# A change to a kernel

A Trainium2 kernel in raw Bass. Each change is traced through the code before it is run; then its result is given, and at the end why.

## The inputs

From the reference program:

~~~python
kernel_name = 'mk_flamingo_gated_d1_seqx_r4_4e9aef'
~~~

The reference program's inputs, by name, type and shape:

~~~text
x: float32 [8, 256, 256]
ctx_1024: float32 [8, 256, 256]
g_xattn: float32 [1]
g_ffn: float32 [1]
L0_xattn_Wq: float32 [256, 256]
L0_xattn_bq: float32 [256]
L0_xattn_Wk: float32 [256, 256]
L0_xattn_bk: float32 [256]
L0_xattn_Wv: float32 [256, 256]
L0_xattn_bv: float32 [256]
L0_xattn_Wo: float32 [256, 256]
L0_xattn_bo: float32 [256]
L0_ffn_cn_w1: float32 [256, 256]
L0_ffn_cn_b1: float32 [256]
L0_ffn_cn_w2: float32 [256, 128]
L0_ffn_cn_b2: float32 [128]
L0_ffn_cn_w3: float32 [128, 64]
L0_ffn_cn_b3: float32 [64]
L0_ffn_cn_w4: float32 [64, 1]
L0_ffn_cn_b4: float32 [1]
L0_ffn_gc_w1: float32 [256, 128]
L0_ffn_gc_b1: float32 [128]
L0_ffn_gc_w2: float32 [128, 64]
L0_ffn_gc_b2: float32 [64]
L0_ffn_gc_w3: float32 [64, 1]
L0_ffn_gc_b3: float32 [1]
L0_ffn_adaptive_range: float32 [1]
~~~

## The kernel

This version passes the check below. Parts that the changes do not touch are left out, as marked.

~~~python
import concourse.bass as bass
from concourse import mybir
from contextlib import ExitStack
FP32 = mybir.dt.float32
F32R = mybir.dt.float32r
ALU = mybir.AluOpType
ACT = mybir.ActivationFunctionType
AX = mybir.AxisListType
P = 128
B, S, D = 8, 256, 256
H = 16
DK = D // H
C = D // P
TC = S // P
HC = H // C
G = H // 4
SLOT = 32
# ... lines 18 to 27 left out
TP = 2 * TC
# ... lines 29 to 32 left out
LAST = B + 1
TAIL = B + 2
class At:
    def __init__(self, base):
        self.base, self.u, self.ring = base, base % 2, base % RING
    def n(self):
        return self.base
    def back(self, n):
        return At(self.base - n)
    def count(self, per, more):
        return per * self.base + more
    def count_of_parity(self, per):
        return per * (self.base // 2 + 1)
    def count_stacked(self, o):
        uses = self.base // RING
        return STACKED * (uses + 1) + (16 * uses if o == 0 else 0)
class Step:
    def __init__(self, base):
        self.base = base
    def batch(self, stage):
        lag = LAG[stage]
        if not 0 <= self.base - lag < B:
            return None
        return At(self.base - lag)
# ... lines 57 to 59 left out
def build(nc, x, ctx_in, g_xattn, g_ffn, wq, bq, wk, bk, wv, bv, wo, bo,
          w1, b1, w2, b2, w3, b3, w4, b4, gw1, gb1, gw2, gb2, gw3, gb3, arange, out):
    with ExitStack() as stack:
        def sb(name, shape, dt=FP32):
            return stack.enter_context(nc.sbuf_tensor(name, shape, dt))
# ... lines 65 to 67 left out
        sb("stacks", [P, 2 * RING, HC, S])
        place = lambda name, i, shape, dt: nc.alloc_sbuf_tensor_at(name, shape, dt, offset=stacks_at + i * HC * S * 4)
        q_st = [place(f"q_st{u}", 2 * u, [P, HC, S], F32R) for u in range(RING)]
        k_st = [place(f"k_st{u}", 2 * u + 1, [P, HC, S], F32R) for u in range(RING)]
# ... lines 72 to 85 stand in the diff
        w3_sb = sb("w3_sb", [P, 64])
        w4_col = sb("w4_col", [P, 2])
        uv_hi = sb("uv_hi", [P, C, 2 * D], F32R)
        uv_lo = sb("uv_lo", [P, C, 2 * D], F32R)
# ... lines 90 to 102 left out
        tanh_g = sb("tanh_g", [P, 2])
        half_b = sb("half_b", [P, 2])
        sign = sb("sign", [P, 2])
        gain = sb("gain", [P, 3])
# ... lines 107 to 118 stand in the diff
        k_lo = sb("k_lo", [P, 2, C, S], F32R)
        v_sl = sb("v_sl", [P, 2, TC, H, SLOT])
# ... lines 121 to 127 stand in the diff
        x2n = sb("x2n", [P, TC, D])
        ot_hi, ot_lo = (sb(f"ot_{part}", [P, C, S], F32R) for part in ("hi", "lo"))
# ... lines 130 to 132 left out
        x2 = sb("x2", [P, B, TC, D])
        w_raw = x2[:, 0:4, :, :]
        mean_var_all = sb("mean_var_all", [P, B, TC, 2])
# ... lines 136 to 147 stand in the diff
              [x_in[:, k, :, :].rearrange("p t d -> p (t d)") for k in range(TP)]]
# ... lines 149 to 162 left out
        bank = [stack.enter_context(nc.psum_tensor(f"bank{i}", [P, 512], FP32)) for i in range(8)]
        st_bank, s1_bank, pv_bank, misc = bank[0:2], bank[2:4], bank[4], bank[5:8]
        l1_bank, uv_bank, l2_bank, gl_bank, l3_bank, l4_bank = bank[0:2], bank[2:4], bank[4], bank[5], bank[6], bank[7]
# ... lines 166 to 189 left out
        (ident_done, half_neg_done, params_in, gates_in, small_in, bias_in, w_tp_ready, w_t_copied, tanh_done,
         prep_done, gates_ready, w4_zeroed, ones_done, v_zeroed, v_ones, aggr_done, rstd_added, rstd_done, xn_done,
         c_tp_ready, ct_hi_done, x_tp_ready, x_t_copied,
         k_ready, k_hi_done, k_lo_done, q_ready, q_hi_done, q_lo_done, v_ready, v_done,
         s1_ready, s1_maxed, max_hi_done, max_parts_done, max_tp_ready, max_t_copied,
         st_ready, exp_done, pv_done, o_t_copied, o_tp_ready, rden_done, o_normed, o_nt_ready, o_nt_copied,
         xb_done, y_ready, x2_done, aggr2_done, rstd2_added, rstd2_done, x2n_done, x2_tp_ready,
# ... lines 197 to 243 stand in the diff
            return coef[:, b // 2, i, b % 2, t:t + 1]
        block = stack.enter_context(nc.Block())
        @block.sync
        def _(sp):
# ... lines 248 to 250 left out
            def load_context(at):
                if at.base >= 2:
                    sp.wait_ge(c_tp_ready, at.back(2).count(1, 1))
                sp.dma_start(c_in[:, at.u, :, :],
                             ctx_in[at.n(), :, :].rearrange("(t p) d -> p t d", p=P)).then_inc(c_loaded[at.u], 16)
            def stack_part(at, stack, i, part, o):
                sp.dma_start(stack[at.ring][i:P:PARTS, o * HC // 2:(o + 1) * HC // 2, :].bitcast(FP32),
                             part[:, at.u, o, :].bitcast(FP32)).then_inc(stacked[at.ring][o], 16)
            def stack_queries(at, blocks):
                if 0 in blocks:
                    if at.base < RING:
                        sp.wait_ge(q_zeroed[at.ring], HC if at.ring else 1)
                    else:
                        sp.wait_ge(st_ready, at.back(RING).count(16, 16))
                        sp.wait_ge(zeros_done, 1)
                        sp.dma_start(q_st[at.ring][MAX_ROWS[0]:P:GROUP_ROWS, :, :].bitcast(FP32), zeros[:, :].unsqueeze(1).to_broadcast([2, HC, S])).then_inc(stacked[at.ring][0], 16)
# ... lines 267 to 270 left out
                sp.wait_ge(q_lo_done, at.count(2, 1 + blocks[-1]))
                for o in blocks:
                    stack_part(at, q_st, 1, q_lo, o)
            def stack_keys(at, blocks):
# ... lines 275 to 281 left out
                sp.wait_ge(k_lo_done, at.count(2, 1 + blocks[-1]))
                for o in blocks:
                    stack_part(at, k_st, 2, k_lo, o)
            def store_max(at, half):
                if at.base == B - 2 and half == 0:
                    return
                sp.wait_ge(max_t_copied, at.count(2, half + 1))
# ... lines 289 to 350 left out
        def _(pool):
# ... lines 352 to 359 left out
            def load_small(pairs, done):
                for dst, src in pairs:
                    pool.dma_start(dst, src, allow_slow_non_contiguous=True).then_inc(done, 16)
# ... lines 363 to 366 left out
            def fill_values():
                nc.gpsimd.memset(v_sl[:, :, :, :, DK:SLOT].rearrange("p u t h e -> p (u t h) e"), 0.0).then_inc(v_zeroed, 1)
                pool.wait_ge(v_zeroed, 1)
                nc.gpsimd.memset(v_sl[:, :, :, :, DK:DK + 1].rearrange("p u t h e -> p (u t h) e"), 1.0).then_inc(v_ones, 1)
# ... lines 371 to 374 left out
            def low_second(i, full, hi, lo, done):
                for c in range(C):
                    pool.wait_ge(full_done[i], c + 1)
                    nc.gpsimd.tensor_tensor(lo[:, 1, c, :], full[:, c, :], hi[:, 1, c, :].bitcast(FP32), ALU.subtract).then_inc(done, 1)
# ... lines 379 to 416 left out
            def residual(d):
                pool.wait_ge(gates_ready, 1)
                if d.base >= 1:
                    pool.wait_ge(x2_done, d.count(1, 0))
                for t in range(TC):
                    nc.gpsimd.tensor_tensor(x_b[:, t, :], x_in[:, d.n(), t, :], bo_bc[:, :], ALU.add).then_inc(xb_done, 1)
# ... lines 423 to 491 left out
        def _(pe):
# ... lines 493 to 524 left out
            def project(psum, pairs, ready, blocks):
                for co in blocks:
                    product(psum[:, co * S:(co + 1) * S], [(w[:, co * P:(co + 1) * P], src) for src, w in pairs]).then_inc(ready, 1)
            def project_row(psum, pairs, ready, t):
                product(psum[:, t * D:(t + 1) * D], [(src[:, t * P:(t + 1) * P], w) for src, w in pairs]).then_inc(ready, 1)
# ... lines 530 to 533 left out
            def max_product(b, j, i, t):
                psum = max_psum(b, j, i)
# ... lines 536 to 545 left out
            def max_bank_free(b, j, n):
# ... lines 547 to 550 left out
                elif j == 1:
                    pe.wait_ge(q_lo_done, 2)
                    pe.wait_ge(k_lo_done, 2)
# ... lines 554 to 585 left out
            def times_values(c, j):
                g, t = j // 2, j % 2
                pe.wait_ge(exp_done, c.count(16, 2 * j + 2))
                if j == 0:
                    pe.wait_ge(v_done, c.count(1, 1))
                if j == 0 and c.base == 0:
                    pe.wait_ge(max_t_copied, 2)
                if j % 4 == 0 and (c.base > 0 or j):
# ... lines 594 to 600 stand in the diff
                times_values(c, j)
                times_values(c, j + 1)
# ... lines 603 to 611 stand in the diff
                                    ident[:, :]).then_inc(max_tp_ready, 1)
            def transpose_outputs(st, d, half):
                pe.wait_ge(o_t_copied, d.count(2, half + 1))
                psum = free_bank(pe, st, "o_a" if half == 0 else "o_b")
                for t in range(TC):
                    for i in range(2):
                        last = nc.tensor.transpose(psum[:, (2 * t + i) * P:(2 * t + i + 1) * P],
                                                   o_t[:, d.u, 2 * half + i, t * P:(t + 1) * P], ident[:, :])
                last.then_inc(o_tp_ready, 1)
            def products(p, k):
                n = TP * p + k
                if k == 0:
# ... lines 624 to 631 stand in the diff
                    pe.wait_ge(s1_maxed, 16 * B)
                elif n >= TP + 2:
                    pe.wait_ge(uv_done, n - 1)
# ... lines 635 to 641 left out
            def layer1(n):
                p = n % PAIRS
                if n < PAIRS:
                    pe.wait_ge(uv_done, TP * (p + 1))
                    src = lambda k: uv[p][k]
                else:
                    pe.wait_ge(mixed_done, n - PAIRS + 1)
                    src = lambda k: mixed[:, p, k, :]
# ... lines 650 to 666 left out
            def layer3(n):
                pe.wait_ge(g2_done, n + 1)
                if n == 0:
                    pe.wait_ge(state_ready, 2 * (B - 1))
                if n >= 1:
                    pe.wait_ge(g3_done, n)
                for half in range(2):
                    last = nc.tensor.matmul(l3_bank[64 * half:64 * (half + 1), 0:S], w3_sb[:, :],
                                            h2[n % 2][:, half * S:(half + 1) * S], start=True, stop=True)
# ... lines 676 to 681 stand in the diff
                    last = nc.tensor.matmul(l4_bank[:, 2 * t:2 * t + 2], h3[n % 2][:, t * P:(t + 1) * P], w4_col[:, :],
                                            start=True, stop=True)
                last.then_inc(l4_ready, 1)
            def output_bias():
                pe.wait_ge(bv_repeated, C)
                pe.wait_ge(w_lo_done, 3)
                product(misc[0][:, 0:D], [(x2n[:, ci, 0:P], part[:, ci, :].bitcast(FP32)) for part in (wo_hi, wo_lo) for ci in range(C)]
                        ).then_inc(wo_bv_ready, 1)
            def transpose_context(st, a):
                pe.wait_ge(c_loaded[a.u], a.count_of_parity(16))
                transposes(free_bank(pe, st, "c_t"), c_in[:, a.u, :, :], c_tp_ready)
            def transpose_x(st, a):
                pe.wait_ge(xn_done, a.count(1, 1))
                transposes(free_bank(pe, st, "x_t"), xn, x_tp_ready)
            def project_k(st, a, blocks=range(C)):
                pe.wait_ge(ct_lo_done, a.count(1, 1))
                psum = free_bank(pe, st, "k") if blocks[0] == 0 else projected(a, "k", 1)
                project(psum, times_kv((ct_hi[:, a.u, :, :], ct_lo[:, a.u, :, :]), 0), k_ready, blocks)
            def project_q(st, a, blocks=range(C)):
                pe.wait_ge(x_t_copied, a.count(1, 1))
                psum = free_bank(pe, st, "q") if blocks[0] == 0 else projected(a, "q", 1)
                project(psum, times_q(x_t), q_ready, blocks)
            def project_v(st, b, t):
# ... lines 705 to 711 stand in the diff
                transposes(free_bank(pe, st, "o_nt"), o_n, o_nt_ready)
            def project_y(st, d):
                pe.wait_ge(ot_lo_done, d.count(1, 1))
# ... lines 715 to 762 stand in the diff
                        if j == 1:
                            project_q(Step(0), At(1))
                        if j == 2:
                            project_k(Step(0), At(1))
# ... lines 767 to 776 left out
                        if j == 7:
# ... lines 778 to 789 stand in the diff
            transpose_weight(1, weight_bank[1])
# ... lines 791 to 801 left out
            transpose_weight(3, weight_bank[3])
# ... lines 803 to 809 stand in the diff
            transpose_outputs(tail, last, 1)
# ... lines 811 to 822 left out
            pe.wait_ge(x2_done, B)
            transposes(misc[0], x2n, x2_tp_ready)
            layer2(2)
            pe.wait_ge(state_ready, 2 * B)
# ... lines 827 to 854 left out
        def _(act):
            for i, w in ((1, wk), (0, wq)):
                for c in range(C):
                    act.dma_start(w_raw[:, i, c, :], w.rearrange("(o h c r) i -> o c r h i", o=C, c=C, r=DK)[c]).then_inc(weight_in[i], 16)
            def copy_weight(i, psum):
                w = W_ORDER[i]
                act.wait_ge(w_tp_ready, i + 1)
                nc.scalar.copy(weight_columns(wkv_hi, w) if w in (1, 2) else flat(wo_hi), psum[:, :]).then_inc(w_t_copied, 1)
            def split_hi(p):
                act.wait_ge(state_ready, 2 * (2 * p + 2))
                if p < 2:
                    for last in (B - 3, B - 2, B - 1):
                        for o in range(C):
                            act.wait_ge(stacked[last % RING][o], At(last).count_stacked(o))
                else:
                    act.wait_ge(uv_ready, TP * (p - 1))
                for ci in range(C):
                    nc.scalar.copy(x_hi[p % 2][ci], state[:, 2 * p:2 * p + 2, ci, :]).then_inc(x_hi_done, 1)
            def copy_uv(p, k):
                act.wait_ge(uv_ready, TP * p + k + 1)
                nc.scalar.copy(uv[p][k], uv_psum(TP * p + k)[:, :]).then_inc(uv_done, 1)
# ... lines 876 to 894 left out
            def gelu3(n):
# ... lines 896 to 898 left out
                nc.scalar.activation(h3[n % 2], l3_bank[:, 0:S], ACT.Gelu, bias=b3_sb[:, :]).then_inc(g3_done, 1)
# ... lines 900 to 904 left out
            def tanh_z(n):
                act.wait_ge(l4_ready, n + 1)
                nc.scalar.activation(tz[:, n, :, :].rearrange("p h t -> p t h"),
                                     l4_bank[:, 0:2 * TC].rearrange("p (t h) -> p t h", h=2), ACT.Tanh,
# ... lines 909 to 918 stand in the diff
                act.wait_ge(k_ones[0], 1)
# ... lines 920 to 923 left out
            def copy_full(i, dst, psum):
                for c in range(C):
                    nc.scalar.activation(dst[:, c, :], psum[:, c * S:(c + 1) * S], ACT.Identity,
                                         bias=bqk[:, i, c:c + 1]).then_inc(full_done[i], 1)
            def split_k(a, blocks=range(C)):
                project_hi(a, 1, k_hi, k_ready, k_hi_done, "k", blocks)
            def copy_max(at, half, use):
                act.wait_ge(max_tp_ready, at.count(2, half + 1))
                if at.base >= 1:
                    act.wait_ge(max_stored[half], at.count(MAX_STORED, 0))
                nc.scalar.copy(max_t[half][:, :], max_bank(at, use)[0:2 * HC * TC, 0:P]).then_inc(max_t_copied, 1)
                if at.base == B - 2 and half == 0:
                    act.wait_ge(max_t_copied, at.count(2, 1))
                    for i in range(2):
                        act.dma_start(q_st[at.ring][MAX_ROWS[i]:P:GROUP_ROWS, 0:HC // 2, :].bitcast(FP32),
                                      max_t[0][i * HC * TC:(i + 1) * HC * TC, :].bitcast(FP32)).then_inc(max_stored[0], 16)
            def copy_outputs(at, half):
                act.wait_ge(pv_done, at.count(8, 4 * half + 4))
# ... lines 942 to 953 stand in the diff
                for ci in range(C):
                    nc.scalar.activation(state[:, e.n(), ci, :], psum[:, ci * S:(ci + 1) * S], ACT.Identity,
                                         accum_out=sums[:, ci, e.n():e.n() + 1]).then_inc(state_ready, 1)
            def step(st):
                a, b, c, d, e = (st.batch(x) for x in STAGES)
                for j in range(8):
# ... lines 960 to 1006 stand in the diff
                            copy_values(b)
                            copy_max(b, 0, "max0")
                        if j == 5:
                            copy_context(a)
                        if j == 6:
                            split_q(a)
# ... lines 1013 to 1027 stand in the diff
                            copy_uv(2, j - 6)
                if st.base == 2:
                    act.wait_ge(gates_in, 16 * 6)
                    nc.scalar.activation(tanh_g[:, :], scal[:, 0:2], ACT.Tanh).then_inc(tanh_done, 1)
# ... lines 1032 to 1043 left out
            run_steps(step)
            last = At(B - 1)
# ... lines 1046 to 1052 stand in the diff
            copy_normed(last)
            gelu3(0)
# ... lines 1055 to 1064 left out
            nc.scalar.activation(gh1[:, :], gl_bank[:, 0:B], ACT.Gelu, bias=gb1_sb[:, :], scale=1.0 / S).then_inc(gl_done, 1)
# ... lines 1066 to 1096 left out
        def _(dve):
            nc.vector.memset(ones[:, :], 1.0).then_inc(ones_done, 1)
            nc.vector.memset(k_st[0][:, :, :].bitcast(FP32), 1.0).then_inc(k_ones[0], 1)
            def low_part(dst, psum, hi, hi_done, count, done):
                dve.wait_ge(hi_done, count)
                nc.vector.tensor_tensor(dst, psum, hi.bitcast(FP32), ALU.subtract).then_inc(done, 1)
            def weight_lo(i):
                w = W_ORDER[i]
                low_part(weight_columns(wkv_lo, w), weight_bank[i][:, :], weight_columns(wkv_hi, w), w_t_copied, i // 2 + 1, w_lo_done)
# ... lines 1106 to 1119 stand in the diff
            def prepare_signs():
# ... lines 1121 to 1130 left out
            def split_w1(j):
                if j == 0:
                    dve.wait_ge(params_in, 16 * 5)
                    dve.wait_ge(signs_done, 1)
                moved, ci = divmod(j % 4, C)
                cols = slice(moved * D, (moved + 1) * D)
                factor = (sign[:, 1 - ci:2 - ci] if moved else ones[:, 0:1])
                w1_rows = w1_sb[:, 1 - ci if moved else ci, :]
                if j < 4:
                    nc.vector.tensor_scalar(uv_hi[:, ci, cols], w1_rows, factor, None, ALU.mult).then_inc(w1_split, 1)
                else:
                    dve.wait_ge(w1_split, 4)
                    nc.vector.scalar_tensor_tensor(uv_lo[:, ci, cols], w1_rows, factor,
                                                   uv_hi[:, ci, cols].bitcast(FP32), ALU.mult, ALU.subtract
                                                   ).then_inc(w1_split, 1)
# ... lines 1146 to 1151 left out
            def split_max(at, half):
# ... lines 1153 to 1155 left out
                hi, lo = (max_parts[:, half, i, :, :, :].rearrange("p c h t -> p c (h t)") for i in range(2))
# ... lines 1157 to 1159 left out
                nc.vector.tensor_tensor(lo, nm, hi.bitcast(FP32), ALU.subtract).then_inc(max_parts_done, 1)
# ... lines 1161 to 1171 left out
            def residual_sum(d):
# ... lines 1173 to 1179 stand in the diff
            def output_statistics(d):
# ... lines 1181 to 1184 left out
            def project_lo(at, i, hi, lo, hi_done, done, use, blocks):
                for c in blocks:
                    dve.wait_ge(hi_done, at.count(2, blocks[-1] + 1))
                    nc.vector.scalar_tensor_tensor(lo[:, at.u, c, :], projected(at, use, c)[:, c * S:(c + 1) * S], bqk[:, i, c:c + 1],
# ... lines 1189 to 1195 stand in the diff
                if half == 0 and d.base >= 1:
                    dve.wait_ge(o_nt_ready, d.count(1, 0))
                nc.vector.tensor_tensor(o_n[:, :, half * P:(half + 1) * P].rearrange("p t (h e) -> p t h e", e=DK),
                                        src[:, :, :, 0:DK], rd.unsqueeze(3).to_broadcast([P, TC, HC, DK]),
                                        ALU.mult).then_inc(o_normed, 1)
            def split_lo(p):
                for ci in range(C):
                    dve.wait_ge(x_hi_done, 2 * p + ci + 1)
# ... lines 1204 to 1210 stand in the diff
                    dve.wait_ge(x_tp_ready, a.count(1, 0))
# ... lines 1212 to 1215 left out
            def low_q(a, blocks=range(C)):
                project_lo(a, 0, q_hi, q_lo, q_hi_done, q_lo_done, "q", blocks)
            def low_k(a, blocks=range(C)):
                project_lo(a, 1, k_hi, k_lo, k_hi_done, k_lo_done, "k", blocks)
            def step(st):
                a, b, c, d, e = (st.batch(x) for x in STAGES)
                for j in range(8):
                    if j == 0 and c:
                        split_max(c, 1)
                    if j == 4 and b:
# ... lines 1226 to 1233 stand in the diff
                        if j == 5:
                            input_statistics(At(3))
                        if j == 6:
                            split_context(a)
# ... lines 1238 to 1255 stand in the diff
                        low_k(a)
                    if j == 6 and d:
# ... lines 1258 to 1269 stand in the diff
                    if st.base == LAST and j == 5:
# ... lines 1271 to 1281 left out
            for o in range(C):
                low_q(At(0), (o,))
                low_k(At(0), (o,))
            weight_lo(2)
# ... lines 1286 to 1292 stand in the diff
            output_statistics(last)
# ... lines 1294 to 1309 left out
            def finish_tiles(tiles):
                for b, t in tiles:
                    if (b, t) in SCALED_BY_ACT:
                        dve.wait_ge(out_scaled, SCALED_BY_ACT.index((b, t)) + 1)
# ... lines 1314 to 1392 left out
~~~

## The check

Each version is built for the chip and then run in the instruction-level simulator with its race detector on. The run must end, and the outputs must be finite and agree with the reference within bounds. A version can fail by a data race, a semaphore race, a deadlock, NaN or inf, wrong values, a read of memory that it has not written, or a refusal by the build. The simulator fills memory that was never written with NaN and refuses most reads of bytes that still belong to an earlier tile.

## Change 1, to the kernel above

~~~diff
--- before.py
+++ after.py
@@ -72,14 +72,20 @@
         xr = place("xr", 0, [P, B, TC, D], FP32)
         mixed = place("mixed", 2, [P, PAIRS, TP, D], FP32)
         tw = place("tw", 4, [P, B, TC, D], FP32)
-        uv_2 = sb("uv_2", [P, TP, 2 * D])
+        rooms_at = -(-nc.sbuf_base // 32) * 32
+        sb("rooms", [P, 10, 2 * D])
+        room = lambda name, i, shape, dt: nc.alloc_sbuf_tensor_at(name, shape, dt, offset=rooms_at + i * 2 * D * 4)
+        wkv_hi, wkv_lo = (room(f"wkv_{part}", 2 * i, [P, 2, C, D], F32R) for i, part in enumerate(("hi", "lo")))
+        ct_hi, ct_lo = (room(f"ct_{part}", 4 + 2 * i, [P, 2, C, S], F32R) for i, part in enumerate(("hi", "lo")))
+        wq_t = room("wq_t", 8, [P, C, D], FP32)
+        x_t = room("x_t", 9, [P, C, S], FP32)
+        uv_2 = room("uv_2", 0, [P, TP, 2 * D], FP32)
+        uv_0 = [room(f"uv_0{k}", i, [P, 2 * D], FP32) for k, i in enumerate((4, 6, 8, 9))]
         ident = sb("ident", [P, P])
         ones = sb("ones", [P, P])
         zeros = sb("zeros", [2, S])
         half_neg = sb("half_neg", [P, TC])
         eps = sb("eps", [P, TC])
-        wkv_hi, wkv_lo = (sb(f"wkv_{part}", [P, 2, C, D], F32R) for part in ("hi", "lo"))
-        wq_t = sb("wq_t", [P, C, D])
         wo_hi, wo_lo = (sb(f"wo_{part}", [P, C, D], F32R) for part in ("hi", "lo"))
         w1_sb = sb("w1_sb", [P, C, D])
         w2_sb = sb("w2_sb", [P, C, P])
@@ -107,12 +113,10 @@
         x_in = sb("x_in", [P, B, TC, D])
         c_in = sb("c_in", [P, 2, TC, D])
         xn = sb("xn", [P, TC, D])
-        x_t = sb("x_t", [P, C, S])
         stats = sb("stats", [P, TC, 6])
         mean_var = sb("mean_var", [P, TC, 2])
         var_eps = sb("var_eps", [P, TC])
         rstd = sb("rstd", [P, TC])
-        ct_hi, ct_lo = (sb(f"ct_{part}", [P, 2, C, S], F32R) for part in ("hi", "lo"))
         q_hi = sb("q_hi", [P, 2, C, S], F32R)
         q_lo = sb("q_lo", [P, 2, C, S], F32R)
         k_hi = sb("k_hi", [P, 2, C, S], F32R)
@@ -121,7 +125,7 @@
         neg_max = sb("neg_max", [P, 2, C, HC // 2, TC])
         max_parts = sb("max_parts", [P, 2, 2, C, HC // 2, TC], F32R)
         max_t = [sb(f"max_t{half}", [2 * HC * TC, P], F32R) for half in range(2)]
-        probs = sb("probs", [P, 4, 4, S])
+        probs = sb("probs", [P, 8, 4, S])
         o_t = sb("o_t", [P, 2, G, S])
         o_n = sb("o_n", [P, TC, D])
         x_b = sb("x_b", [P, TC, D])
@@ -136,12 +140,11 @@
         mean_all = mean_var_all[:, :, :, 0]
         rstd_all = sb("rstd_all", [P, B, TC])
         state = x_in
-        uv_0 = sb("uv_0", [P, TP, 2 * D])
         sums = sb("sums", [P, C, B])
         h1 = [v_sl[:, u, :, :, :].rearrange("p t h e -> p t (h e)") for u in range(2)]
         h2 = [probs[:, 0, 2 * u:2 * u + 2, :].rearrange("p a s -> p (a s)") for u in range(2)]
         h3 = [probs[:, 1, u, :] for u in range(2)]
-        uv = [[uv_0[:, k, :] for k in range(TP)],
+        uv = [[uv_0[k][:, :] for k in range(TP)],
               [c_in[:, 0, :, :].rearrange("p t d -> p (t d)"), c_in[:, 1, :, :].rearrange("p t d -> p (t d)"),
                xn[:, :, :].rearrange("p t d -> p (t d)"), o_t[:, 0, 0:2, :].rearrange("p g s -> p (g s)")],
               [uv_2[:, k, :] for k in range(TP)],
@@ -197,47 +200,69 @@
          state_ready, l1_ready, g1_done, l2_ready, g2_done, l3_ready, g3_done, l4_ready, tanh_z_done, coup_done,
          x_hi_done, x_parts_done, uv_ready, uv_done, mixed_done, xr_done, tw_done, gl_ready, gl_done, base_done,
           signs_done, w_lo_done, ct_lo_done, bv_repeated, wo_bv_ready, wo_bv_added, out_scaled, coefficients_done, w1_split, ot_lo_done) = [sem_of[n] for n in names]
-        USES = [
-            [("o_a", "D", o_normed, 2, 1), ("o_b", "D", o_normed, 2, 2), ("o_nt", "D", ot_lo_done, 1, 1), ("y", "D", x2_done, 1, 1)],
-            [("max1", "C", max_t_copied, 2, 2), ("v", "B", v_done, 1, 1), ("c_t", "A", ct_lo_done, 1, 1),
-             ("k", "A", k_lo_done, 2, 2), ("x2_t", "E", state_ready, 2, 2)],
+        FIRST_USES = [
+            [],
+            [("v", "B", v_done, 1, 1), ("c_t", "A", ct_lo_done, 1, 1), ("k", "A", k_lo_done, 2, 2)],
             [("x_t", "A", x_t_copied, 1, 1), ("max0", "B", max_t_copied, 2, 1), ("q", "A", q_lo_done, 2, 2)],
         ]
-        def bank_of(use):
-            return next(m for m in range(3) if any(u[0] == use for u in USES[m]))
+        USES = [
+            [("max1", "C", max_t_copied, 2, 2), ("o_b", "D", o_normed, 2, 2), ("o_nt", "D", ot_lo_done, 1, 1),
+             ("max0", "B", max_t_copied, 2, 1), ("o_a", "C", o_normed, 2, 1)],
+            [("c_t", "A", ct_lo_done, 1, 1), ("k", "A", k_lo_done, 2, 2), ("x_t", "A", x_t_copied, 1, 1)],
+            [("v", "B", v_done, 1, 1), ("x2_t", "E", state_ready, 2, 2), ("y", "D", x2_done, 1, 1), ("q", "A", q_lo_done, 2, 2)],
+        ]
+        TURNS = {(2, "c_t"): (k_lo_done, 2 * 3), (2, "v"): (q_lo_done, 2 * 3), (2, "max0"): (v_done, 2),
+                 (2, "q"): (max_t_copied, 3), (2, "o_a"): (wo_bv_added, 1), (TAIL, "x2_t"): (uv_done, TP), (TAIL, "y"): (ot_lo_done, B)}
+        def bank_for(use, at):
+            n = at.base
+            if use == "max1":
+                return pv_bank if n == 0 else misc[0]
+            if use == "max0":
+                return misc[2] if n < 2 else misc[0]
+            if use == "x_t":
+                return misc[2] if n < 3 else misc[1]
+            if use == "v":
+                return misc[1] if n == 0 else misc[2]
+            if use == "y":
+                return misc[2] if n < B - 1 else misc[0]
+            if use == "x2_t":
+                return misc[2] if n < B - 2 else misc[1]
+            return {"o_a": misc[0], "o_b": misc[0], "o_nt": misc[0], "c_t": misc[1], "k": misc[1], "q": misc[2]}[use]
         def free_bank(pe, st, use):
-            m = bank_of(use)
-            order = USES[m]
+            turn = TURNS.get((st.base, use))
+            m, order = next((m, order) for m, order in enumerate(FIRST_USES if st.base < 2 else USES) if any(u[0] == use for u in order))
             i = [u[0] for u in order].index(use)
-            for back in range(1, 3 * len(order)):
+            if turn is not None:
+                pe.wait_ge(turn[0], turn[1])
+            for back in range(1, 3 * len(order) if turn is None else 0):
                 name, stage, signal, per, more = order[(i - back) % len(order)]
                 at = Step(st.base + (i - back) // len(order)).batch(stage)
-                if at is not None and at.base == 0 and name == "max1":
+                if at is None or name == "max1" and at.base == 0:
                     continue
-                if at is not None and at.base == 1 and name in "qk":
+                if at.base == 1 and name in "qk":
                     pe.wait_ge(full_done["qk".index(name)], C)
                     break
-                if at is not None:
-                    pe.wait_ge(signal, at.count(per, more))
-                    break
-            return misc[m]
+                pe.wait_ge(signal, at.count(per, more))
+                break
+            return bank_for(use, order_batch(st, use))
+        def order_batch(st, use):
+            return next(st.batch(u[1]) for order in USES for u in order if u[0] == use)
         def max_bank(at, use):
-            if use == "max1" and at.base == 0:
-                return pv_bank
-            return misc[1] if use == "max0" and at.base == B - 1 else misc[bank_of(use)]
+            return bank_for(use, at)
         def projected(at, use, c):
-            return st_bank["qk".index(use)] if at.base == 0 and c == 1 else misc[bank_of(use)]
+            return st_bank["qk".index(use)] if at.base == 0 and c == 1 else bank_for(use, at)
         def max_psum(b, j, i):
             return st_bank[i] if b.base == 0 and j % 2 else s1_bank[i]
         def uv_psum(n):
-            return misc[2] if n < TP else uv_bank[n % 2]
+            return misc[1] if n < TP else uv_bank[n % 2]
         weight_bank = [pv_bank, misc[0], pv_bank, misc[0]]
         def flat(x):
             return x[:, :, :].rearrange("p c n -> p (c n)")
         def weight_columns(part, w):
             return part[:, w // 2, :, :].rearrange("p c n -> p (c n)")
         W_ORDER = (1, 0, 2, 3)
-        FIRST_PRODUCTS = (2, 3, 4, 7)
+        FIRST_PRODUCTS = (2, 3, 6, 7)
+        SECOND_PRODUCTS = (1, 2, 3, 5)
         SCALED_BY_ACT = ((2, 0), (2, 1), (5, 0), (5, 1), (4, 1), (6, 0), (6, 1), (7, 0), (7, 1))
         ON_POOL = (4, 0)
         def factor(b, i, t):
@@ -594,7 +619,7 @@
                     pe.wait_ge(o_t_copied, c.count(2, j // 4))
                 for i in range(4):
                     last = nc.tensor.matmul(pv_bank[SLOT * i:SLOT * (i + 1), g % 2 * S:(g % 2 + 1) * S],
-                                            v_sl[:, c.u, t, 4 * g + i, :], probs[:, j % 4, 2 * (i % 2) + i // 2, :],
+                                            v_sl[:, c.u, t, 4 * g + i, :], probs[:, j, 2 * (i % 2) + i // 2, :],
                                             start=(t == 0), stop=(t == TC - 1))
                 last.then_inc(pv_done, 1)
             def times_value_pair(c, j):
@@ -603,9 +628,7 @@
             def transpose_max(st, at, half, use):
                 pe.wait_ge(max_parts_done, at.count(2, half + 1))
                 psum = max_bank(at, use)
-                if use == "max0" and at.base == B - 1:
-                    pe.wait_ge(v_done, B)
-                elif use == "max0" or at.base > 0:
+                if use == "max0" or at.base > 0:
                     free_bank(pe, st, use)
                 nc.tensor.transpose(psum[0:2 * HC * TC, 0:P],
                                     max_parts[:, half, :, :, :, :].bitcast(FP32).rearrange("p a c h t -> p (a c h t)"),
@@ -624,8 +647,7 @@
                     pe.wait_ge(x_parts_done, 2 * (p + 1))
                 if n == 0:
                     pe.wait_ge(w1_split, 8)
-                    pe.wait_ge(q_lo_done, 2 * B)
-                    pe.wait_ge(max_t_copied, 2 * (B - 2) + 1)
+                    pe.wait_ge(x_t_copied, B)
                 elif n < TP:
                     pe.wait_ge(uv_done, n)
                 elif n == TP:
@@ -676,6 +698,8 @@
                 last.then_inc(l3_ready, 1)
             def layer4(n):
                 pe.wait_ge(g3_done, n + 1)
+                if n == 0:
+                    pe.wait_ge(x2_done, B - 1)
                 if n >= 1:
                     pe.wait_ge(tanh_z_done, n)
                 for t in range(TC):
@@ -705,7 +729,7 @@
                 if b.base == 0:
                     pe.wait_ge(w_t_copied, 2)
                     pe.wait_ge(w_lo_done, 2)
-                psum = free_bank(pe, st, "v") if t == 0 else misc[bank_of("v")]
+                psum = free_bank(pe, st, "v") if t == 0 else bank_for("v", b)
                 project_row(psum, times_kv((ct_hi[:, b.u, :, :], ct_lo[:, b.u, :, :]), 1), v_ready, t)
             def transpose_normed(st, d):
                 pe.wait_ge(o_normed, d.count(2, 2))
@@ -715,48 +739,49 @@
                 project_rows(free_bank(pe, st, "y"), times_o((ot_hi, ot_lo)), y_ready)
             def transpose_state(st, e):
                 pe.wait_ge(x2n_done, e.count(1, 1))
-                if e.base == B - 4:
-                    pe.wait_ge(max_t_copied, 2 * (B - 1) + 1)
                 transposes(free_bank(pe, st, "x2_t"), x2n, x2_tp_ready)
             def step(st):
                 a, b, c, d, e = (st.batch(x) for x in STAGES)
                 for j in range(8):
                     scores(b, c, j)
                     if j == 0 and d:
+                        times_value_pair(d, 4)
                         times_value_pair(d, 6)
-                    if j in (2, 4, 6) and c:
-                        times_value_pair(c, j - 2)
-                    if j == 0:
-                        if d:
-                            if d.base == 0:
-                                pe.wait_ge(wo_bv_added, 1)
-                            transpose_outputs(st, d, 0)
+                    if j == 4 and c:
+                        times_value_pair(c, 0)
+                        times_value_pair(c, 2)
+                    if j == 6 and st.base == LAST:
+                        times_value_pair(c, 4)
+                    if j == 1:
                         if c:
                             transpose_max(st, c, 1, "max1")
-                    if j == 1:
                         if b and st.base > 1:
                             project_v(st, b, 0)
                             project_v(st, b, 1)
+                        if a and st.base > 1:
+                            transpose_context(st, a)
+                    if j == 2:
                         if d:
                             transpose_outputs(st, d, 1)
-                    if j == 2 and st.base == LAST:
-                        transpose_state(st, e)
-                    if j == 2 and a and st.base > 1:
-                        transpose_context(st, a)
+                        if e:
+                            transpose_state(st, e)
                     if j == 3:
                         if d:
                             transpose_normed(st, d)
                         if a and st.base > 1:
-                            transpose_x(st, a)
-                    if j == 4:
+                            project_k(st, a)
+                    if j == 5:
                         if b and st.base > 1:
                             transpose_max(st, b, 0, "max0")
+                        if d:
+                            project_y(st, d)
+                        if st.base == 2:
+                            output_bias()
+                    if j == 6:
+                        if c:
+                            transpose_outputs(st, c, 0)
                         if a and st.base > 1:
-                            project_k(st, a)
-                    if j == 5 and d:
-                        project_y(st, d)
-                    if j == 6 and e and st.base < LAST:
-                        transpose_state(st, e)
+                            transpose_x(st, a)
                     if j == 7 and a and st.base > 1:
                         project_q(st, a)
                     if st.base == 1:
@@ -778,12 +803,10 @@
                             project_k(st, a)
                     if st.base == B and j in FIRST_PRODUCTS:
                         products(0, FIRST_PRODUCTS.index(j))
-                    if st.base == LAST and 1 <= j < 1 + TP:
-                        products(1, j - 1)
+                    if st.base == LAST and j in SECOND_PRODUCTS:
+                        products(1, SECOND_PRODUCTS.index(j))
                     if st.base == LAST and j >= 6:
                         products(2, j - 6)
-                if st.base == 2:
-                    output_bias()
             for _ in range(WARM):
                 nc.tensor.transpose(misc[1][:, 0:P], ident[:, :], ident[:, :])
             transpose_weight(0, weight_bank[0])
@@ -803,7 +826,6 @@
             run_steps(step)
             tail, last = Step(TAIL), At(B - 1)
             times_value_pair(last, 6)
-            transpose_outputs(tail, last, 0)
             layer1(0)
             transpose_state(tail, At(B - 2))
             products(2, 2)
@@ -909,10 +931,10 @@
                                      bias=half_b[:, 0:1], scale=0.5).then_inc(tanh_z_done, 1)
             def copy_context(a):
                 act.wait_ge(c_tp_ready, a.count(1, 1))
-                nc.scalar.copy(ct_hi[:, a.u, :, :].rearrange("p c s -> p (c s)"), misc[bank_of("c_t")][:, :]).then_inc(ct_hi_done, 1)
+                nc.scalar.copy(ct_hi[:, a.u, :, :].rearrange("p c s -> p (c s)"), bank_for("c_t", a)[:, :]).then_inc(ct_hi_done, 1)
             def copy_x_t(a):
                 act.wait_ge(x_tp_ready, a.count(1, 1))
-                nc.scalar.copy(x_t[:, :, :].rearrange("p c s -> p (c s)"), misc[bank_of("x_t")][:, :]).then_inc(x_t_copied, 1)
+                nc.scalar.copy(x_t[:, :, :].rearrange("p c s -> p (c s)"), bank_for("x_t", a)[:, :]).then_inc(x_t_copied, 1)
             def split_q(a, blocks=range(C)):
                 project_hi(a, 0, q_hi, q_ready, q_hi_done, "q", blocks)
             def stack_first_keys():
@@ -942,12 +964,12 @@
                 nc.scalar.copy(o_t[:, at.u, 2 * half:2 * half + 2, :].rearrange("p g s -> p (g s)"), pv_bank[:, :]).then_inc(o_t_copied, 1)
             def copy_normed(d):
                 act.wait_ge(o_nt_ready, d.count(1, 1))
-                nc.scalar.copy(flat(ot_hi), misc[bank_of("o_nt")][:, :]).then_inc(o_nt_copied, 1)
+                nc.scalar.copy(flat(ot_hi), misc[0][:, :]).then_inc(o_nt_copied, 1)
             def copy_values(b):
                 act.wait_ge(v_ready, b.count(2, 2))
                 if b.base == 0:
                     act.wait_ge(v_ones, 1)
-                nc.scalar.copy(v_sl[:, b.u, :, :, 0:DK], misc[bank_of("v")][:, :].rearrange("p (t h e) -> p t h e", t=TC, e=DK)
+                nc.scalar.copy(v_sl[:, b.u, :, :, 0:DK], bank_for("v", b)[:, :].rearrange("p (t h e) -> p t h e", t=TC, e=DK)
                                ).then_inc(v_done, 1)
             def copy_state(e, psum):
                 act.wait_ge(x2_tp_ready, e.count(1, 1))
@@ -960,47 +982,46 @@
                     if c:
                         for i in range(2):
                             act.wait_ge(st_ready, c.count(16, 2 * j + i + 1))
-                            if i == 0 and (c.base > 0 or j >= 4):
-                                act.wait_ge(pv_done, c.count(8, j - 3))
+                            if i == 0 and c.base > 0:
+                                act.wait_ge(pv_done, c.count(8, j - 7))
                             e_row = 1 - i
-                            nc.scalar.activation(probs[:, j % 4, 2 * e_row:2 * e_row + 2, :].rearrange("p i s -> p (i s)"),
+                            nc.scalar.activation(probs[:, j, 2 * e_row:2 * e_row + 2, :].rearrange("p i s -> p (i s)"),
                                                  st_bank[e_row][:, :], ACT.Exp, scale=DK ** -0.5).then_inc(exp_done, 1)
                     if j == 0:
                         if d:
                             copy_outputs(d, 1)
+                    if j == 1:
                         if c:
                             copy_max(c, 1, "max1")
-                    if j == 1:
                         if b and st.base > 1:
                             copy_values(b)
-                    if j == 2 and st.base == LAST:
-                        copy_state(e, misc[bank_of("x2_t")])
                     if j == 2 and a and st.base > 1:
                         copy_context(a)
                     if j == 3:
                         if d:
                             copy_normed(d)
                         if a and st.base > 1:
-                            copy_x_t(a)
+                            split_k(a)
                     if j == 4:
+                        if e:
+                            copy_state(e, bank_for("x2_t", e))
                         if c:
                             copy_outputs(c, 0)
-                        if b and st.base > 1:
-                            copy_max(b, 0, "max0")
-                        if a and st.base > 1:
-                            split_k(a)
-                    if j == 7:
-                        if e and st.base < LAST:
-                            copy_state(e, misc[bank_of("x2_t")])
-                        if a and st.base > 1:
-                            split_q(a)
+                    if j == 5 and b and st.base > 1:
+                        copy_max(b, 0, "max0")
+                    if j == 6 and a and st.base > 1:
+                        copy_x_t(a)
+                    if j == 7 and a and st.base > 1:
+                        split_q(a)
+                    if j == 7 and st.base == B - 1:
+                        split_hi(0)
                     if st.base == 1:
                         if j == 1:
                             split_q(At(1))
-                            copy_full(0, o_n, misc[bank_of("q")])
+                            copy_full(0, o_n, bank_for("q", At(1)))
                         if j == 2:
                             split_k(At(1))
-                            copy_full(1, x_b, misc[bank_of("k")])
+                            copy_full(1, x_b, bank_for("k", At(1)))
                         if j == 3:
                             copy_x_t(a)
                         if j == 4:
@@ -1013,15 +1034,13 @@
                         if j == 7:
                             split_k(a)
                     if st.base == B:
-                        if j == 1:
-                            split_hi(0)
                         if j in FIRST_PRODUCTS:
                             copy_uv(0, FIRST_PRODUCTS.index(j))
                         if j == 5:
                             split_hi(1)
                     if st.base == LAST:
-                        if 1 <= j < 1 + TP:
-                            copy_uv(1, j - 1)
+                        if j in SECOND_PRODUCTS:
+                            copy_uv(1, SECOND_PRODUCTS.index(j))
                         if j == 5:
                             split_hi(2)
                         if j >= 6:
@@ -1046,7 +1065,7 @@
             copy_outputs(last, 1)
             act.wait_ge(prep_done, 1)
             gelu1(0)
-            copy_state(At(B - 2), misc[bank_of("x2_t")])
+            copy_state(At(B - 2), bank_for("x2_t", At(B - 2)))
             copy_uv(2, 2)
             gelu1(1)
             gelu2(0)
@@ -1106,14 +1125,15 @@
             def output_weight_lo():
                 low_part(flat(wo_lo), weight_bank[3][:, :], flat(wo_hi), w_t_copied, 3, w_lo_done)
             def split_normed(d):
-                low_part(flat(ot_lo), misc[bank_of("o_nt")][:, :], flat(ot_hi), o_nt_copied, d.count(1, 1), ot_lo_done)
+                low_part(flat(ot_lo), misc[0][:, :], flat(ot_hi), o_nt_copied, d.count(1, 1), ot_lo_done)
             def copy_query_weight():
                 dve.wait_ge(w_tp_ready, 2)
                 nc.vector.tensor_copy(flat(wq_t), weight_bank[1][:, :]).then_inc(wq_copied, 1)
-            def prepare_gates():
+            def add_output_bias():
                 dve.wait_ge(wo_bv_ready, 1)
                 dve.wait_ge(gates_in, 16 * 6)
                 nc.vector.tensor_tensor(bo_bc[:, :], bo_bc[:, :], misc[0][:, 0:D], ALU.add).then_inc(wo_bv_added, 1)
+            def prepare_gates():
                 dve.wait_ge(tanh_done, 1)
                 dve.wait_ge(wo_bv_added, 1)
                 nc.vector.tensor_scalar(bo_bc[:, :], bo_bc[:, :], tanh_g[:, 0:1], None, ALU.mult).then_inc(gates_ready, 1)
@@ -1173,7 +1193,7 @@
                 dve.wait_ge(y_ready, d.count(1, 1))
                 dve.wait_ge(xb_done, d.count(2, 2))
                 nc.vector.scalar_tensor_tensor(x2[:, d.n(), :, :].rearrange("p t d -> p (t d)"),
-                                               misc[0][:, :], tanh_g[:, 0:1], x_b[:, :, :].rearrange("p t d -> p (t d)"),
+                                               bank_for("y", d)[:, :], tanh_g[:, 0:1], x_b[:, :, :].rearrange("p t d -> p (t d)"),
                                                ALU.mult, ALU.add).then_inc(x2_done, 1)
                 dve.wait_ge(x2_done, d.count(1, 1))
                 nc.vector.bn_stats(stats2[:, 0, :], x2[:, d.n(), 0, :])
@@ -1189,7 +1209,7 @@
                                                    hi[:, at.u, c, :].bitcast(FP32), ALU.add, ALU.subtract).then_inc(done, 1)
             def norm_outputs(d, half):
                 dve.wait_ge(o_tp_ready, d.count(2, half + 1))
-                src = misc[bank_of("o_a")][:, :].rearrange("p (t h e) -> p t h e", t=TC, e=SLOT)
+                src = misc[0][:, :].rearrange("p (t h e) -> p t h e", t=TC, e=SLOT)
                 rd = rden[:, :, :, :].rearrange("p t g i -> p t (g i)")
                 nc.vector.reciprocal(rd, src[:, :, :, DK]).then_inc(rden_done, 1)
                 dve.wait_ge(rden_done, d.count(2, half + 1))
@@ -1204,7 +1224,7 @@
                     nc.vector.tensor_tensor(x_lo[p % 2][ci], state[:, 2 * p:2 * p + 2, ci, :],
                                             x_hi[p % 2][ci].bitcast(FP32), ALU.subtract).then_inc(x_parts_done, 1)
             def split_context(a):
-                low_part(flat(ct_lo[:, a.u, :, :]), misc[bank_of("c_t")][:, :], flat(ct_hi[:, a.u, :, :]), ct_hi_done, a.count(1, 1), ct_lo_done)
+                low_part(flat(ct_lo[:, a.u, :, :]), bank_for("c_t", a)[:, :], flat(ct_hi[:, a.u, :, :]), ct_hi_done, a.count(1, 1), ct_lo_done)
             def normalize_input(a):
                 dve.wait_ge(rstd_done, a.count(1, 1))
                 if a.base >= 1:
@@ -1226,8 +1246,8 @@
                         split_max(b, 0)
                     if b:
                         max_of(b, j)
-                    if j == 0 and d:
-                        norm_outputs(d, 0)
+                    if j == 0 and 2 < st.base < B:
+                        low_q(At(st.base))
                     if st.base == 1:
                         if j == 0:
                             split_context(At(1))
@@ -1238,18 +1258,20 @@
                     if st.base == 2 and j == 0:
                         dve.wait_ge(k_lo_done, 4)
                         low_k(At(2))
-                    if st.base == 2 and j == 6:
+                    if st.base == 2 and j == 4:
                         output_weight_lo()
-                    if j == 1 and 1 < st.base < B:
-                        if st.base == 2:
-                            dve.wait_ge(q_lo_done, 4)
+                    if st.base == 2 and j == 5:
+                        add_output_bias()
+                    if j == 1 and st.base == 2:
+                        dve.wait_ge(q_lo_done, 4)
                         low_q(At(st.base))
-                    if j == 2 and d:
-                        norm_outputs(d, 1)
-                    if j == 4 and 1 < st.base and st.base + 2 < B:
+                    if j == 1 and 1 < st.base and st.base + 2 < B:
                         input_statistics(At(st.base + 2))
-                    if j == 3 and a and st.base > 1:
-                        split_context(a)
+                    if j == 2:
+                        if d:
+                            norm_outputs(d, 1)
+                        if a and st.base > 1:
+                            split_context(a)
                     if j == 4 and d:
                         split_normed(d)
                     if j == 5 and a and st.base > 1:
@@ -1258,12 +1280,13 @@
                         residual_sum(d)
                     if j == 7 and d:
                         output_statistics(d)
+                    if j == 7 and c:
+                        norm_outputs(c, 0)
                     if st.base == 2 and j == 7:
                         prepare_signs()
-                    if 3 <= st.base <= 6 and j == 5:
-                        split_w1(2 * (st.base - 3))
-                        split_w1(2 * (st.base - 3) + 1)
-                    if st.base == B and j == 1:
+                    if 3 <= st.base <= 6 and j in (1, 3):
+                        split_w1(2 * (st.base - 3) + j // 2)
+                    if st.base == B and j == 0:
                         split_lo(0)
                     if st.base == B and j == 5:
                         split_lo(1)
@@ -1286,7 +1309,6 @@
             input_statistics(At(2))
             run_steps(step)
             last = At(B - 1)
-            norm_outputs(last, 0)
             norm_outputs(last, 1)
             split_normed(last)
             residual_sum(last)
~~~

### Trace

1. Hunks in order.
- Memory: `rooms` (ten 2048-byte slots) holds wkv_hi/lo, ct_hi/lo, wq_t and x_t, with `uv_2` and `uv_0` laid over them. `probs` grows from 4 to 8 slots.
- Banks: `FIRST_USES`, a new `USES`, `TURNS` and `bank_for` replace `bank_of`. `uv_psum` moves to misc[1] for n < 4.
- PE: probs is indexed by j, the `products` and `layer4` waits change, and value products, max, context, state, k, x and output transposes move. `output_bias` goes to j 5.
- ACT: the exp wait becomes `j - 7`; copies move; `split_hi(0)` goes to step B-1, j 7.
- DVE: the bias add splits off; `norm_outputs(c, 0)` goes to j 7; low_q, statistics, split_w1 and split_lo(0) move.

2. Lags. `low_q(At(st.base))` follows a project_q(a) issued one step before, so a = s+1. The LAST and TAIL calls on batch 7 and batch 6 fit c = s-2, d = s-3, e = s-4, and b is s-1.

3. Space and overlays. Old uv_0 and uv_2 cost 8192 bytes each. Probs grows by 4·4·256·4 = 16384. The rest of `rooms` is 20480, equal to the tiles it replaces. Net growth is zero plus alignment.
- wkv fills slots 0-3, ct_hi 4-5, ct_lo 6-7, wq_t 8, x_t 9.
- uv_0 takes 4, 6, 8, 9: ct_hi[0], ct_lo[0], wq_t, x_t. Is ct_hi[0] still read in step 8? Batch 7 has u = 1 (slots 5 and 7). Batch 6's last reader is project_v at step 7, j 1. wq_t and x_t are last read by project_q(7) at step 6, j 7. copy_uv waits for `uv_ready` from later matmuls, and PE matmuls complete in program order, as the Trainium skill's TensorE page states.
- uv_2 covers wkv, last read by project_v(7) at step 8, j 1. It is written from LAST, j 6.

4. Probs ring. Exp of (c, j) overwrites the slot read by (c-1, j), whose completion is pv_done 8(c-1)+j+1 = 8c+j-7. That is exactly `c.count(8, j - 7)`. The value pairs 4 and 6 of c-1 are issued at PE j 0, before the exps of j 4..7 need them. Pair 0 at j 4 waits for o_t_copied 2c, given by ACT at j 0; pair 4 waits for 2c+1, given at ACT j 4. At LAST, j 6, pair 4 needs exps through j 5, already issued. No cycle appears.

5. v_sl. Pairs 4 and 6 of d now run at j 0, while copy_values(b) writes the same parity at j 1. It waits for v_ready of project_v(b), which is later in PE order than those pairs.

6. misc[0], order max1(c), o_b(d), o_nt(d), max0(b), o_a(c), matches PE j 1, 2, 3, 5, 6.
- Step 2: max1(0) is in pv_bank and max0(1) in misc[2]. weight_bank[3] is released by w_lo_done 3, which output_bias awaits. o_a(0) awaits wo_bv_added 1. DVE does the low part at j 4 and the add at j 5, so the chain runs forward.
- Step 5: max1(3) waits for o_normed 5 from o_a(2), being 2·2+1, where the preceding use was c = 2.
- LAST: o_a(7) skips the absent max0 and waits for ot_lo_done 7.
- TAIL: o_b skips max1 (no batch) and finds o_a(7), o_normed 15, given by DVE at LAST, j 7. y(7) waits for ot_lo_done 8.

7. misc[1]. c_t(3) waits for k_lo_done 6, the k of batch 2. Then k waits for ct_lo_done, x_t for k_lo_done, and the next c_t for x_t_copied. products n = 0 waits for `x_t_copied, B`, the bank's last user at step 6. At TAIL, state 6 waits for uv_done 4, and layer3 waits for state_ready 14.

8. misc[2], order v, x2_t, y, q, matches j 1, 2, 5, 7. v(1) at step 2 waits for q_lo_done 6. DVE supplies it at j 1 after max_of(b, 1), whose scores PE issued first. max0(1) waits for v_done 2, and q(3) for max_t_copied 3. v(2) at step 3 waits for q_lo_done 8, given by DVE at j 0. y(0) falls back to v(2). y(6) waits for state_ready 12, from ACT at LAST, j 4. layer4 waits for x2_done 7, the last misc[2] use.

9. Does norm_outputs(0, 0) at step 2, j 7 destroy o_n while Pool still reads it as batch 1's full q? DVE itself waited for `q_lo_done, 4` at j 1, so Pool's reads are over. Later batches wait for `o_nt_ready, d.count(1, 0)`. o_normed still rises as (c,0), then (c,1).

10. split_hi(0) at step 7, j 7 waits for stacked of batches 5, 6 and 7. q_lo(7) is made at DVE step 7, j 0, k_lo(7) in step 6. The stacks hold six places, so RING is 3 and the query stack waits for st_ready of batch 4, complete in step 6. state_ready 4 is long met. SP's step order is left out; only a queue placing batch 7 behind store_max(6, 1) would stall here. split_lo(0) at step 8, j 0 waits for x_hi_done.

11. products and states. FIRST_PRODUCTS 2, 3, 6, 7 match on PE and ACT, and so do SECOND_PRODUCTS 1, 2, 3, 5. split_hi(1) at step 8, j 5 needs states 0..3. split_hi(2) at LAST, j 5 needs state_ready 12, met at ACT j 4. uv[1][3] overlays o_t[0] half 0, transposed for batch 6 at step 8, j 6. split_w1 gets indices 0..7 from j 1 and 3.

12. Context and state. copy_context(a) overwrites ct_hi[b.u]. PE issues project_v(b) before the context transpose it waits for, so this closes. transpose_state(e) at j 2 needs x2n of e, whose statistics ended in the previous step. Pool's order is left out.

13. input_statistics moves from j 4 to j 1. mean_var is single, and the normalize_input call is not printed. A normalization of a placed at j 0 stays clear; one at j 1 or 2 would not. If it is chained to x_tp_ready of the same step, now raised at j 6, it could hang. The printed lines do not decide this. The call of prepare_gates is also unprinted, but its wait on wo_bv_added is kept.

14. Weighing. No printed line shows a fault. Every bank handover and overlay has a count that agrees. The riskiest new access is uv_0 over ct_hi[0], wq_t and x_t, closed by `uv_ready` after in-order PE reads. What remains is a hang through unprinted SP, Pool or normalization order. The forecast is a pass.

Verdict before the run: it passes the check (chance of passing: 75 in 100).

### Result

The version passed the check. It also gave the right result on a Trainium2 chip.

## Why change 1 passed

A near version failed with a data race:

~~~text
RaceCondition: Single-core race (core 0)
READ(ct_hi_60) without proper synchronization with prior op WRITE(ct_hi_60) which is Activation instruction #39, but this READ is only synchronized with Activation instructions through #37.
Prior Instruction I-3015 : ACT TensorCopy wait:S[c_tp_ready]>=4 out=[dt.float32r@ct_hi_60_set+512:[[1024, 128], [1, 512]]] in=[dt.float32@bank6_set:[[512, 128], [1, 512]]]  update:S[ct_hi_done]++1
[cut]
~~~

From that version to this one (the hunks that bear on the fault; 13 others are left out):

~~~diff
--- before.py
+++ after.py
@@ -757,8 +756,7 @@
                         if c:
                             transpose_max(st, c, 1, "max1")
-                        if d:
-                            if d.base == 0:
-                                pe.wait_ge(wo_bv_added, 1)
-                            transpose_outputs(st, d, 0)
+                        if b and st.base > 1:
+                            project_v(st, b, 0)
+                            project_v(st, b, 1)
                         if a and st.base > 1:
                             transpose_context(st, a)
@@ -766,8 +764,5 @@
                         if d:
                             transpose_outputs(st, d, 1)
-                        if b and st.base > 1:
-                            project_v(st, b, 0)
-                            project_v(st, b, 1)
-                        if st.base == LAST:
+                        if e:
                             transpose_state(st, e)
                     if j == 3:
@@ -1000,11 +994,8 @@
                         if c:
                             copy_max(c, 1, "max1")
-                        if a and st.base > 1:
-                            copy_context(a)
-                    if j == 2:
                         if b and st.base > 1:
                             copy_values(b)
-                        if st.base == LAST:
-                            copy_state(e, bank_for("x2_t", e))
+                    if j == 2 and a and st.base > 1:
+                        copy_context(a)
                     if j == 3:
                         if d:
~~~

The place that could most easily break is `ct_hi`, which has two halves chosen by parity. In each steady step `copy_context(a)` overwrites the half that `project_v(st, b, t)` still reads, because a and b are two batches apart. At step 2, a = 3 and b = 1, both with u = 1.

In this version PE issues `project_v(st, b, 0)` and `project_v(st, b, 1)` at j 1 before `transpose_context(st, a)`. The copy waits for `c_tp_ready` at `a.count(1, 1)`. Matmuls complete in program order (the TensorE page), so a met wait means that the value products have read the old half.

The near version put the context transpose at j 1 and the value products at j 2. Nothing then ordered ACT's write before or after those reads. Its message names that write: `wait:S[c_tp_ready]>=4` is batch 3, and `ct_hi_60_set+512` is the half u = 1. The message does not name the reader. It is likely `project_v` of batch 1 on PE, which reads that half with no wait on this copy. The rule that a read and a write need an order comes from the message; the parity and the PE order come from the code. What the near version does on a chip is not run.

The trace in hindsight. The forecast was right. Step 12 decided it: "PE issues project_v(b) before the context transpose it waits for". That is the order the near version lacked, though the last step named uv_0 over `rooms` as the riskiest access instead.



Step 10 rested on left-out lines for RING and for SP's order, step 12 for Pool's order, and step 13 for the call of `normalize_input` and for `prepare_gates`. The pass settles the hangs feared in steps 10 and 13 for this version; it does not show where those calls stand.

To carry over. When a change moves the fill of a two-slot buffer or PE's last read of its old contents, check at the same parity that a wait ahead of the overwrite covers that last read, for instance by a semaphore raised by that read or by a later matmul in PE's queue. Here the value products of b stand before the context transpose of a on PE.
